# Normalised deformable convolution followed by a pooled, dynamically weighted depthwise convolution

A Trainium2 kernel in raw Bass, and a series of changes to it. Each change is traced through the code, then its result is given.

Each of eight images is cut into twelve row chunks, and every engine runs its own program over the same steps: two images unrolled, a `Fori` loop, then the tail. The sync engine issues all DMAs, among them those into the rings of SBUF buffers `xv`, `st` and `yc`, into the shifted copies `sa`, `sw`, `ya` and `yb`, and out of the ring `ot`. The tensor engine computes the offset, deformable and depthwise convolutions in PSUM and small averages and biases in `sm`; the scalar engine applies tanh, sums statistics and reads `sm`; the vector engine samples bilinearly and drains `dc`; Pool computes the normalisation scalars, scales weights and sets pads. Order between and within engines rests on counting semaphores whose wait values are computed from image and chunk numbers. `wait_apart` follows a wait on a loop value with an increment of `passed`.

## The inputs

The reference program's inputs, by name, type and shape:

~~~text
x: float32 [8, 32, 192, 192]
L0_conv_w_off: float32 [64, 32, 3, 3]
L0_conv_b_off: float32 [64]
L0_conv_w_dcn: float32 [32, 32, 3, 3]
L0_conv_b_dcn: float32 [32]
L1_conv_w1: float32 [32, 64]
L1_conv_b1: float32 [64]
L1_conv_w2: float32 [64, 288]
L1_conv_b2: float32 [288]
~~~

## The kernel

This version passes the check below.

~~~python
from contextlib import ExitStack
import numpy as np
import concourse.bass as bass
from concourse import mybir
F32 = mybir.dt.float32
BF16 = mybir.dt.bfloat16
U16 = mybir.dt.uint16
ALU = mybir.AluOpType
ACT = mybir.ActivationFunctionType
AX = mybir.AxisListType
P = 128
C = 32
G = P // C
B, H, W = 8, 192, 192
HW = H * W
WP = W + 2
NB = 4
CHUNKS = H // (G * NB)
HALF = NB // 2
N = NB * W
NH = HALF * W
BLOCKS = H // G
HID = 64
EPS = 1e-5
CNT = HW // G
STILES = 8
SW = CNT // STILES
XS, SS, CS = 3, 3, 4
ABOVE, MID, BELOW = 0, 1, 2
BANK = 512
K_AVG, K_EYE, K_CEN = slice(0, P), slice(P, P + C), slice(P + C, P + C + 6)
M_REL, M_SQ, M_LOC, V_SQ, V_LOC, DEV, DEV_SQ, V_ALL, V_EPS, D_STD = (
    slice(i, i + 1) for i in range(10))
C_XM, C_XV, C_OB, C_DB, C_YM, C_YV, C_HID, C_TAP, C_WB = 0, 1, 2, 4, 5, 6, 7, 8, 14
BANDS = [(g, o) for o in range(2) for g in range(G) if 0 <= g - o <= 2]
LOADED = 16 * (1 + 5 * len(BANDS) + 3 * G + 1)
X_STEPS, Y_STEPS = 9, 14
LERPS = 6
PADDED = 4
def x_dmas(j):
    return 3 * G
def s_dmas(j):
    return 4 + (j % SS == SS - 1 and j != CHUNKS - 1) + (j % SS == 0 and j != 0)
def ring_total(b, j, slots, dmas):
    mine = range(j % slots, CHUNKS, slots)
    return b * (16 * sum(dmas(i) for i in mine)) + 16 * sum(dmas(i) for i in mine if i <= j)
def ring_before(b, j, slots, dmas):
    return ring_total(b, j, slots, dmas) - 16 * dmas(j)
def wait(eng, sem, value):
    if not isinstance(value, int) or value > 0:
        eng.wait_ge(sem, value)
def pads_set(b, j):
    return PADDED * b + (min(j, 2) + 1 if j < CHUNKS - 1 else PADDED)
def small_base(b):
    if isinstance(b, int):
        if b == 0:
            return 3
        if b == B:
            return 7 + 9 * (B - 2) + 6
    return (b - 1) * 9 + 7
def block_kernel(nc, x, w_off, b_off, w_dcn, b_dcn, w1, b1, w2, b2, consts, out):
    with ExitStack() as ctx:
        def sb(name, shape, dt=F32):
            return ctx.enter_context(nc.sbuf_tensor(name, shape, dt))
        def sem(name):
            return ctx.enter_context(nc.semaphore(name))
        xv = [sb(f"xv{s}", [P, 3, NB, WP]) for s in range(XS)]
        nb = [sb(f"nb{s}", [P, 3, NB, W]) for s in range(2)]
        du = [sb(f"du{s}", [P, NB, W]) for s in range(2)]
        dv = [sb(f"dv{s}", [P, NB, W]) for s in range(2)]
        mu = [sb(f"mu{s}", [P, NB, W], BF16) for s in range(2)]
        mv = [sb(f"mv{s}", [P, NB, W], BF16) for s in range(2)]
        sc = [sb(f"sc{s}", [P, NB, WP]) for s in range(2)]
        sa = sb("sa", [P, SS * NB, WP])
        sw = sb("sw", [P, SS * NB, WP])
        yc = [sb(f"yc{s}", [P, NB, W]) for s in range(CS)]
        ya = sb("ya", [P, BLOCKS, WP])
        yb = sb("yb", [P, BLOCKS, WP])
        ot = [sb(f"ot{s}", [P, NB, W]) for s in range(2)]
        st = [sb(f"st{s}", [P, SW]) for s in range(2)]
        junk = sb("junk", [P, N], BF16)
        wo = sb("wo", [P, 2, 3, 2 * C])
        wos = sb("wos", [P, 2, 3, 2 * C])
        wd = sb("wd", [P, 3, 2 * C])
        wds = sb("wds", [P, 3, 2 * C])
        wy = sb("wy", [P, 3, 2 * C])
        w1r = sb("w1r", [P, HID])
        w2r = sb("w2r", [HID, 6, P])
        b2r = sb("b2r", [P, 6])
        b1c = sb("b1c", [HID, 1])
        bo = sb("bo", [P, 2])
        bd = sb("bd", [P, 1])
        kc = sb("kc", [P, P + C + 6])
        zero = sb("zero", [P, 2 * WP])
        xs1 = sb("xs1", [P, STILES])
        xs2 = sb("xs2", [P, STILES])
        ys1 = sb("ys1", [P, 2 * CHUNKS])
        ys2 = sb("ys2", [P, CHUNKS])
        xn = sb("xn", [P, 16])
        yn = sb("yn", [P, 16])
        half = sb("half", [P, 1])
        npiv = sb("npiv", [P, 1])
        mx = sb("mx", [P, 1])
        vx = sb("vx", [P, 1])
        rx = sb("rx", [P, 1])
        nmx = sb("nmx", [P, 1])
        mxs = sb("mxs", [P, 1])
        mxp = sb("mxp", [P, 1])
        nmy = sb("nmy", [P, 1])
        my = sb("my", [P, 1])
        vy = sb("vy", [P, 1])
        ry = sb("ry", [P, 1])
        my_neg = sb("my_neg", [P, 1])
        pooled = sb("pooled", [P, 1])
        hid = sb("hid", [HID, 1])
        tapr = sb("tapr", [P, 6])
        tap = sb("tap", [P, 6])
        ob = sb("ob", [P, 2])
        db = sb("db", [P, 1])
        wb = sb("wb", [P, 1])
        z = ctx.enter_context(nc.psum_tensor("z", [P, 2, 2, BANK], F32))
        dc = ctx.enter_context(nc.psum_tensor("dc", [P, 2, BANK], F32))
        dw = ctx.enter_context(nc.psum_tensor("dw", [P, BANK], F32))
        sm = ctx.enter_context(nc.psum_tensor("sm", [P, BANK], F32))
        loaded = sem("loaded")
        cleared = sem("cleared")
        x_in = [sem(f"x_in{s}") for s in range(XS)]
        st_in = [sem(f"st_in{s}") for s in range(2)]
        y_in = [sem(f"y_in{s}") for s in range(CS)]
        s_sh = [sem(f"s_sh{s}") for s in range(SS)]
        y_sh = [sem(f"y_sh{s}") for s in range(CS)]
        o_out = [sem(f"o_out{s}") for s in range(2)]
        piv = sem("piv")
        centred = sem("centred")
        bo_half = sem("bo_half")
        st_used = sem("st_used")
        x_row = sem("x_row")
        y_row = sem("y_row")
        pads = sem("pads")
        off_mm = sem("off_mm")
        z_read = sem("z_read")
        mirror = sem("mirror")
        prepped = sem("prepped")
        lerp = sem("lerp")
        x_free = sem("x_free")
        sampled = sem("sampled")
        dcn_mm = sem("dcn_mm")
        y_done = sem("y_done")
        y_sq = sem("y_sq")
        dw_mm = sem("dw_mm")
        o_done = sem("o_done")
        small = sem("small")
        small_rd = sem("small_rd")
        x_tot = sem("x_tot")
        y_tot = sem("y_tot")
        x_step = sem("x_step")
        y_step = sem("y_step")
        wo_ok = sem("wo_ok")
        wd_ok = sem("wd_ok")
        wy_ok = sem("wy_ok")
        mxs_ok = sem("mxs_ok")
        mxp_ok = sem("mxp_ok")
        nmy_ok = sem("nmy_ok")
        passed = sem("passed")
        block = ctx.enter_context(nc.Block())
        xi = x.rearrange("b c (k g) w -> b g c k w", g=G)
        oi = out.rearrange("b c (k g) w -> b g c k w", g=G)
        def wait_apart(eng, sem, value):
            if not isinstance(value, int):
                eng.wait_ge(sem, value)
                eng.sem_inc(passed, 1)
            elif value > 0:
                eng.wait_ge(sem, value)
        def cid(b, j):
            return b * CHUNKS + j
        def all_steps(eng, step):
            def image(b, last, own, nxt, prev, prev2):
                for j in range(last):
                    step(b, j, own, nxt, prev, prev2)
            image(0, CHUNKS, True, True, False, False)
            image(1, CHUNKS, True, True, True, False)
            with eng.Fori(2, B - 1) as b:
                image(b, CHUNKS, True, True, True, True)
            image(B - 1, CHUNKS, True, False, True, True)
            image(B, CHUNKS, False, False, True, True)
            image(B + 1, 2, False, False, False, True)
        def dw_at(b, j, prev, prev2):
            if j >= 2:
                return (b - 1, j - 2) if prev else None
            return (b - 2, CHUNKS - 2 + j) if prev2 else None
        def dcn_at(b, j, own, prev):
            if j >= 2:
                return [(b, j - 2)] if own else []
            if j == 0 and prev:
                return [(b - 1, CHUNKS - 2), (b - 1, CHUNKS - 1)]
            return []
        def y_at(b, j, own, prev):
            if j >= 3:
                return [(b, j - 3)] if own else []
            if j == 0 and prev:
                return [(b - 1, CHUNKS - 3)]
            if j == 1 and prev:
                return [(b - 1, CHUNKS - 2), (b - 1, CHUNKS - 1)]
            return []
        @block.sync
        def _(sp):
            def x_load(b, j):
                s, k = j % XS, j * NB
                n = cid(b, j)
                wait_apart(sp, x_free, n - XS + 1)
                pj = j - XS
                pb = b if pj >= 0 else b - 1
                if not (isinstance(pb, int) and pb < 0):
                    wait_apart(sp, y_in[pj % CS], ring_total(pb, pj % CHUNKS, CS, lambda i: 1))
                for g in range(G):
                    for v in range(3):
                        up, row = divmod(g - 1 + v, G)
                        k0, k1 = int(k + up < 0), NB - int(k + up + NB > BLOCKS)
                        sp.dma_start(xv[s][C * g:C * g + C, v, k0:k1, 1:W + 1],
                                     xi[b, row, :, k + up + k0:k + up + k1, :]).then_inc(x_in[s], 16)
            def st_load(b, i):
                wait_apart(sp, st_used, b * STILES + i - 1)
                src = x[b].rearrange("c (q r) w -> q c (r w)", q=G)
                for q in range(G):
                    sp.dma_start(st[i % 2][C * q:C * q + C, :], src[q, :, i * SW:(i + 1) * SW])\
                        .then_inc(st_in[i % 2], 16)
            def residual(b, j):
                s = j % CS
                n = cid(b, j)
                wait_apart(sp, x_in[j % XS], ring_total(b, j, XS, x_dmas))
                wait_apart(sp, y_sh[s], ring_before(b, j, CS, lambda i: 4))
                wait_apart(sp, y_sq, n - CS + 1)
                sp.dma_start(yc[s][:], xv[j % XS][:, MID, :, 1:W + 1]).then_inc(y_in[s], 16)
            def s_shift(b, j):
                n, s, k = cid(b, j), j % SS, (j % SS) * NB
                q, done = sc[j % 2], s_sh[j % SS]
                wait_apart(sp, sampled, n + 1)
                wait_apart(sp, dcn_mm, 2 * (n - 1))
                sp.dma_start(sa[C:P, k:k + NB, :], q[0:P - C, :, :]).then_inc(done, 16)
                sp.dma_start(sw[0:P - C, k:k + NB, :], q[C:P, :, :]).then_inc(done, 16)
                top, bottom = slice(0, C), slice(P - C, P)
                if s == SS - 1:
                    sp.dma_start(sa[top, k + 1:k + NB, :], q[bottom, 0:NB - 1, :]).then_inc(done, 16)
                    if j != CHUNKS - 1:
                        sp.dma_start(sa[top, 0:1, :], q[bottom, NB - 1:NB, :]).then_inc(done, 16)
                else:
                    sp.dma_start(sa[top, k + 1:k + NB + 1, :], q[bottom, :, :]).then_inc(done, 16)
                if s == 0:
                    sp.dma_start(sw[bottom, 0:NB - 1, :], q[top, 1:NB, :]).then_inc(done, 16)
                    if j != 0:
                        sp.dma_start(sw[bottom, SS * NB - 1:SS * NB, :], q[top, 0:1, :]).then_inc(done, 16)
                else:
                    sp.dma_start(sw[bottom, k - 1:k + NB - 1, :], q[top, :, :]).then_inc(done, 16)
            def y_shift(b, j):
                n, k, q, done = cid(b, j), j * NB, yc[j % CS], y_sh[j % CS]
                wait_apart(sp, y_done, 2 * (n + 1))
                nxt = j + 2 if j < CHUNKS - 1 else j + 1
                wait_apart(sp, dw_mm, 2 * (cid(b - 1, nxt)))
                sp.dma_start(ya[C:P, k:k + NB, 1:W + 1], q[0:P - C]).then_inc(done, 16)
                sp.dma_start(yb[0:P - C, k:k + NB, 1:W + 1], q[C:P]).then_inc(done, 16)
                top, bottom = slice(0, C), slice(P - C, P)
                m = NB - (j == CHUNKS - 1)
                sp.dma_start(ya[top, k + 1:k + 1 + m, 1:W + 1], q[bottom, 0:m]).then_inc(done, 16)
                m = int(j == 0)
                sp.dma_start(yb[bottom, k + m - 1:k + NB - 1, 1:W + 1], q[top, m:NB]).then_inc(done, 16)
            def store(b, j):
                n, s = cid(b, j), j % 2
                wait_apart(sp, o_done, 2 * (n + 1))
                for g in range(G):
                    sp.dma_start(oi[b, g, :, j * NB:(j + 1) * NB, :], ot[s][C * g:C * g + C])\
                        .then_inc(o_out[s], 16)
            sp.dma_start(kc[:], consts).then_inc(loaded, 16)
            for i in range(2):
                st_load(0, i)
            sp.wait_ge(cleared, 4)
            for g, o in BANDS:
                c, m, t = slice(C * g, C * g + C), slice(C * o, C * o + C), slice(3 * o, 3 * o + 3)
                for i in range(2):
                    sp.dma_start(wo[c, i, :, m], w_off[g - o, i]).then_inc(loaded, 16)
                sp.dma_start(wd[c, :, m], w_dcn[g - o]).then_inc(loaded, 16)
                sp.dma_start(w2r[:, t, c], w2[g - o]).then_inc(loaded, 16)
                sp.dma_start(b2r[c, t], b2[g - o]).then_inc(loaded, 16)
            for g in range(G):
                c = slice(C * g, C * g + C)
                sp.dma_start(bo[c, :], b_off).then_inc(loaded, 16)
                sp.dma_start(bd[c, :], b_dcn).then_inc(loaded, 16)
                sp.dma_start(w1r[c, :], w1).then_inc(loaded, 16)
            sp.dma_start(b1c[:], b1).then_inc(loaded, 16)
            x_load(0, 0)
            for i in range(2, STILES):
                st_load(0, i)
            def step(b, j, own, nxt, prev, prev2):
                if own and j < CHUNKS - 1:
                    x_load(b, j + 1)
                if nxt and j == CHUNKS - 1:
                    x_load(b + 1, 0)
                if nxt and j < STILES:
                    st_load(b + 1, j)
                if own:
                    residual(b, j)
                before = dw_at(b, j - 1, prev, prev2) if j else (
                    (b - 2, CHUNKS - 3) if prev2 else None)
                if before:
                    store(*before)
                if j:
                    if own:
                        s_shift(b, j - 1)
                elif prev:
                    s_shift(b - 1, CHUNKS - 1)
                for y in y_at(b, j, own, prev):
                    y_shift(*y)
            all_steps(sp, step)
            store(B - 1, CHUNKS - 1)
            for s in range(2):
                sp.wait_ge(o_out[s], 16 * G * B * CHUNKS // 2)
        @block.tensor
        def _(pe):
            halves = (slice(0, 2 * C), slice(2 * C, P))
            def conv(acc, weights, above, below):
                for kx in range(3):
                    for m, view in zip(halves, (above, below)):
                        last = nc.tensor.matmul(acc[m, :], weights[:, kx, :], view[:, :, kx:kx + W],
                                                start=kx == 0, stop=kx == 2)
                return last
            def offsets(b, j, i):
                n, s = cid(b, j), j % XS
                if i == 0:
                    pe.wait_ge(x_in[s], ring_total(b, j, XS, x_dmas))
                    pe.wait_ge(pads, pads_set(b, j))
                    if j == 0:
                        pe.wait_ge(wo_ok, b + 1)
                wait(pe, z_read, 2 * (n - 1) + i + 1)
                for h in range(2):
                    k = slice(HALF * h, HALF * h + HALF)
                    last = conv(z[:, i, h, 0:NH], wos[:, i], xv[s][:, ABOVE, k, :], xv[s][:, BELOW, k, :])
                last.then_inc(off_mm, 1)
            def deform(b, j, h):
                n, k = cid(b, j), (j % SS) * NB + HALF * h
                if h == 0:
                    if j == 0:
                        pe.wait_ge(wd_ok, b + 1)
                    for i in (j - 1, j, j + 1):
                        if 0 <= i < CHUNKS:
                            pe.wait_ge(s_sh[i % SS], ring_total(b, i, SS, s_dmas))
                    pe.wait_ge(sampled, cid(b, min(j + 1, CHUNKS - 1)) + 1)
                wait(pe, y_done, 2 * (n - 1) + h + 1)
                conv(dc[:, h, 0:NH], wds, sa[:, k:k + HALF, :], sw[:, k:k + HALF, :]).then_inc(dcn_mm, 1)
            def depthwise(b, j, h):
                n, k = cid(b, j), j * NB + HALF * h
                if h == 0 and j == 0:
                    pe.wait_ge(wy_ok, b + 1)
                    for i in range(CHUNKS - CS, CHUNKS):
                        pe.wait_ge(y_sh[i % CS], ring_total(b, i, CS, lambda i: 4))
                wait(pe, o_done, 2 * n + h)
                conv(dw[:, 0:NH], wy, ya[:, k:k + HALF, :], yb[:, k:k + HALF, :]).then_inc(dw_mm, 1)
            def average(col, src, count):
                wait(pe, small_rd, count)
                nc.tensor.matmul(sm[:, col:col + 1], kc[:, K_AVG], src, start=True, stop=True)\
                    .then_inc(small, 1)
            def biases(cols, sets, mean, count):
                wait(pe, small_rd, count)
                for col, weights in zip(cols, sets):
                    for kx in range(3):
                        for m in halves:
                            last = nc.tensor.matmul(sm[m, col:col + 1], weights[:, kx, :], mean,
                                                    start=kx == 0, stop=kx == 2)
                last.then_inc(small, 1)
            pe.wait_ge(loaded, LOADED)
            def x_norm_mm(b, i, base):
                pe.wait_ge(x_step, X_STEPS * b + (1, 7)[i])
                average((C_XM, C_XV)[i], (xn[:, M_LOC], xn[:, V_ALL])[i], base + i)
            x_norm_mm(0, 0, 0)
            x_norm_mm(0, 1, 0)
            pe.wait_ge(wo_ok, 1)
            biases((C_OB, C_OB + 1), (wos[:, 0], wos[:, 1]), nmx[:], 2)
            def step(b, j, own, nxt, prev, prev2):
                base = small_base(b)
                k = 4 if prev else 0
                dwc, dcs = dw_at(b, j, prev, prev2), dcn_at(b, j, own, prev)
                if own:
                    offsets(b, j, 0)
                if j == 1 and prev:
                    pe.wait_ge(y_tot, b)
                    average(C_YM, yn[:, M_LOC], base)
                if j == 10 and nxt:
                    x_norm_mm(b + 1, 0, base + k + (2 if prev else 1))
                if own:
                    offsets(b, j, 1)
                if j == 1 and prev:
                    pe.wait_ge(y_step, Y_STEPS * (b - 1) + 7)
                    average(C_YV, yn[:, V_ALL], base + 1)
                if j == 10 and nxt:
                    x_norm_mm(b + 1, 1, base + k + (2 if prev else 1))
                if j == 2 and prev:
                    pe.wait_ge(wy_ok, b)
                    biases((C_WB,), (wy,), my_neg[:], base + 4 + (1 if own else 0))
                for h in range(2):
                    if dwc:
                        depthwise(*dwc, h)
                    if j == 1 and prev and h == 0:
                        pe.wait_ge(y_step, Y_STEPS * (b - 1) + 11)
                        wait(pe, small_rd, base + 2)
                        nc.tensor.matmul(sm[0:HID, C_HID:C_HID + 1], w1r[:], pooled[:],
                                         start=True, stop=True).then_inc(small, 1)
                    for d in dcs[:1]:
                        deform(*d, h)
                for d in dcs[1:]:
                    for h in range(2):
                        deform(*d, h)
                if j == 1 and prev:
                    pe.wait_ge(small_rd, base + 3)
                    for t in range(6):
                        last = nc.tensor.matmul(sm[:, C_TAP + t:C_TAP + t + 1], w2r[:, t, :], hid[:],
                                                start=True, stop=True)
                    last.then_inc(small, 1)
                if j == 1 and own:
                    pe.wait_ge(wd_ok, b + 1)
                    biases((C_DB,), (wds,), nmx[:], base + k)
                if j == CHUNKS - 1 and nxt:
                    pe.wait_ge(wo_ok, b + 2)
                    biases((C_OB, C_OB + 1), (wos[:, 0], wos[:, 1]), nmx[:],
                           base + k + (4 if prev else 3))
            all_steps(pe, step)
        @block.scalar
        def _(act):
            def tanh(b, j):
                n, s = cid(b, j), j % 2
                for i, d in enumerate((du, dv)):
                    act.wait_ge(off_mm, 2 * n + i + 1)
                    if i == 0:
                        wait(act, sampled, n - 1)
                    nc.scalar.activation(d[s][:].rearrange("p (h k) w -> p h (k w)", h=2),
                                         z[:, i, :, 0:NH], ACT.Tanh, bias=ob[:, i:i + 1], scale=0.5)\
                        .then_inc(z_read, 1)
            def prepare(b, j):
                n, s, v = cid(b, j), j % 2, xv[j % XS]
                if j == 0:
                    nc.scalar.activation(v[0:C, ABOVE, 0, 1:W + 1], v[0:C, BELOW, 0, 1:W + 1],
                                         ACT.Copy).then_inc(mirror, 1)
                    act.wait_ge(mirror, 2 * b + 1)
                if j == CHUNKS - 1:
                    q = slice(P - C, P)
                    nc.scalar.activation(v[q, BELOW, NB - 1, 1:W + 1], v[q, ABOVE, NB - 1, 1:W + 1],
                                         ACT.Copy).then_inc(mirror, 1)
                    act.wait_ge(mirror, 2 * b + 2)
                nc.scalar.activation(nb[s][:, :, :, 1:W], v[:, :, :, 1:W], ACT.Copy)
                nc.scalar.activation(nb[s][:, :, :, 0:1], v[:, :, :, 2:3], ACT.Copy)
                act.wait_ge(z_read, 2 * n + 2)
                nc.scalar.activation(mu[s][:], du[s][:], ACT.Relu, scale=-1.0)
                nc.scalar.activation(mv[s][:], dv[s][:], ACT.Relu, scale=-1.0)
                nc.scalar.activation(du[s][:], du[s][:], ACT.Abs, scale=0.5)
                nc.scalar.activation(dv[s][:], dv[s][:], ACT.Abs, scale=0.5).then_inc(prepped, 1)
            def finish(b, j, h):
                n, s = cid(b, j), j % 2
                act.wait_ge(dw_mm, 2 * n + h + 1)
                if h == 0:
                    pj = j - 2
                    pb = b if pj >= 0 else b - 1
                    if not (isinstance(pb, int) and pb < 0):
                        act.wait_ge(o_out[s], ring_total(pb, pj % CHUNKS, 2, lambda i: G))
                nc.scalar.activation(ot[s][:, HALF * h:HALF * h + HALF, :].rearrange("p k w -> p (k w)"),
                                     dw[:, 0:NH], ACT.Identity, bias=wb[:]).then_inc(o_done, 1)
            def x_sums(b, i):
                s = i % 2
                act.wait_ge(st_in[s], b * (16 * G * STILES // 2) + 16 * G * (i // 2 + 1))
                if i == 0:
                    act.wait_ge(piv, b + 1)
                nc.scalar.activation(st[s][:], st[s][:], ACT.Identity, bias=npiv[:],
                                     accum_out=xs1[:, i:i + 1]).then_inc(centred, 1)
                act.wait_ge(centred, b * STILES + i + 1)
                nc.scalar.activation(st[s][:], st[s][:], ACT.Square,
                                     accum_out=xs2[:, i:i + 1]).then_inc(st_used, 1)
            def y_square(b, j):
                n, s = cid(b, j), j % CS
                act.wait_ge(y_done, 2 * (n + 1))
                if j == 0:
                    act.wait_ge(x_step, X_STEPS * (b + 1))
                    if not (isinstance(b, int) and b == 0):
                        act.wait_ge(y_step, Y_STEPS * (b - 1) + 1)
                    nc.scalar.activation(nmy[:], nmx[:], ACT.Copy).then_inc(nmy_ok, 1)
                    act.wait_ge(nmy_ok, b + 1)
                wait(act, y_sq, n)
                nc.scalar.activation(junk[:], yc[s][:].rearrange("p k w -> p (k w)"), ACT.Square,
                                     bias=nmy[:], accum_out=ys2[:, j:j + 1]).then_inc(y_sq, 1)
            def totals(first, second, to_first, to_second, signal):
                nc.scalar.activation(first, first, ACT.Identity, scale=1.0 / CNT, accum_out=to_first)
                nc.scalar.activation(second, second, ACT.Identity, scale=1.0 / CNT,
                                     accum_out=to_second).then_inc(signal, 1)
            def x_totals(b):
                act.wait_ge(st_used, (b + 1) * STILES)
                totals(xs1[:], xs2[:], xn[:, M_REL], xn[:, V_SQ], x_tot)
            def y_totals(b):
                act.wait_ge(y_sq, (b + 1) * CHUNKS)
                totals(ys1[:], ys2[:], yn[:, M_LOC], yn[:, V_SQ], y_tot)
            def read(dst, src, count, func=ACT.Identity, **kw):
                act.wait_ge(small, count)
                nc.scalar.activation(dst, src, func, **kw).then_inc(small_rd, 1)
            def x_norm_read(i, count):
                read((mx, vx)[i][:], sm[:, (C_XM, C_XV)[i]:(C_XM, C_XV)[i] + 1], count)
            def off_bias(count):
                act.wait_ge(small, count)
                nc.scalar.activation(ob[:, 0:1], sm[:, C_OB:C_OB + 1], ACT.Identity, bias=bo[:, 0:1], scale=0.5)
                nc.scalar.activation(ob[:, 1:2], sm[:, C_OB + 1:C_OB + 2], ACT.Identity, bias=bo[:, 1:2],
                                     scale=0.5).then_inc(small_rd, 1)
                act.wait_ge(small_rd, count)
            act.wait_ge(loaded, LOADED)
            nc.scalar.activation(bo[:], bo[:], ACT.Copy, scale=0.5).then_inc(bo_half, 1)
            act.wait_ge(bo_half, 1)
            for i in range(STILES):
                x_sums(0, i)
            x_totals(0)
            x_norm_read(0, 1)
            x_norm_read(1, 2)
            off_bias(3)
            def step(b, j, own, nxt, prev, prev2):
                base = small_base(b)
                k = 4 if prev else 0
                dwc = dw_at(b, j, prev, prev2)
                if j == 1 and prev:
                    for y in y_at(b, j, own, prev):
                        y_square(*y)
                    y_totals(b - 1)
                    read(my[:], sm[:, C_YM:C_YM + 1], base + 1)
                if own:
                    if j == 10 and nxt:
                        x_norm_read(0, base + k + (3 if prev else 2))
                    tanh(b, j)
                if j == 1 and prev:
                    read(vy[:], sm[:, C_YV:C_YV + 1], base + 2)
                if j == 10 and nxt:
                    x_norm_read(1, base + k + (4 if prev else 3))
                if j == 2 and prev:
                    read(wb[:], sm[:, C_WB:C_WB + 1], base + 5 + (1 if own else 0), bias=my[:])
                    act.wait_ge(small_rd, base + 5 + (1 if own else 0))
                if dwc:
                    finish(*dwc, 0)
                if j == 1 and prev:
                    read(hid[:], sm[0:HID, C_HID:C_HID + 1], base + 3, ACT.Relu, bias=b1c[:])
                if own:
                    prepare(b, j)
                if dwc:
                    finish(*dwc, 1)
                if j == 1 and prev:
                    read(tapr[:], sm[:, C_TAP:C_TAP + 6], base + 4)
                if j == 1 and own:
                    read(db[:], sm[:, C_DB:C_DB + 1], base + k + 1, bias=bd[:])
                if nxt and j < STILES:
                    x_sums(b + 1, j)
                    if j == STILES - 1:
                        x_totals(b + 1)
                if j != 1:
                    for y in y_at(b, j, own, prev):
                        y_square(*y)
                if j == CHUNKS - 1 and nxt:
                    off_bias(base + k + (5 if prev else 4))
            all_steps(act, step)
        @block.vector
        def _(dve):
            def evacuate(b, j, h):
                n, s = cid(b, j), j % CS
                dve.wait_ge(dcn_mm, 2 * n + h + 1)
                if h == 0:
                    dve.wait_ge(y_in[s], ring_total(b, j, CS, lambda i: 1))
                    if j == 0:
                        dve.wait_ge(small_rd, small_base(b) + (1 if isinstance(b, int) and b == 0 else 5))
                        if not (isinstance(b, int) and b == 0):
                            dve.wait_ge(y_tot, b)
                y = yc[s][:, HALF * h:HALF * h + HALF, :].rearrange("p k w -> p (k w)")
                nc.vector.scalar_tensor_tensor(out=y, in0=dc[:, h, 0:NH], scalar=db[:], in1=y,
                                               op0=ALU.add, op1=ALU.add,
                                               accum_out=ys1[:, 2 * j + h:2 * j + h + 1])\
                    .then_inc(y_done, 1)
            def sample(b, j, middle):
                n, s, v = cid(b, j), j % 2, xv[j % XS]
                at = n * LERPS
                q = nb[s]
                wait_apart(dve, prepped, n + 1)
                m3 = mu[s][:].bitcast(U16).unsqueeze(1).to_broadcast([P, 3, NB, W])
                nc.vector.copy_predicated(q[:, :, :, 1:W - 1], m3[:, :, :, 1:W - 1],
                                          v[:, :, :, 3:W + 1]).then_inc(lerp, 1)
                m1 = mv[s][:].bitcast(U16)
                wait_apart(dve, lerp, at + 1)
                nc.vector.copy_predicated(v[:, ABOVE, :, 1:W + 1], m1, v[:, BELOW, :, 1:W + 1])
                nc.vector.copy_predicated(q[:, ABOVE], m1, q[:, BELOW]).then_inc(lerp, 1)
                middle(0)
                pair = v[:, 0:2, :, 1:W + 1]
                u2 = du[s][:].unsqueeze(1).to_broadcast([P, 2, NB, W])
                dve.wait_ge(lerp, at + 2)
                nc.vector.tensor_tensor(q[:, 0:2], q[:, 0:2], pair, ALU.subtract).then_inc(lerp, 1)
                dve.wait_ge(lerp, at + 3)
                nc.vector.tensor_tensor(q[:, 0:2], q[:, 0:2], u2, ALU.mult).then_inc(lerp, 1)
                dve.wait_ge(lerp, at + 4)
                nc.vector.tensor_tensor(q[:, 0:2], q[:, 0:2], pair, ALU.add).then_inc(x_free, 1)
                middle(1)
                dve.wait_ge(x_free, n + 1)
                nc.vector.tensor_tensor(q[:, 0], q[:, 0], q[:, 1], ALU.subtract).then_inc(lerp, 1)
                dve.wait_ge(lerp, at + 5)
                nc.vector.tensor_tensor(q[:, 0], q[:, 0], dv[s][:], ALU.mult).then_inc(lerp, 1)
                if j == 0:
                    nc.vector.tensor_copy(mxs[:], mx[:]).then_inc(mxs_ok, 1)
                    dve.wait_ge(mxs_ok, b + 1)
                pj = j - 2
                pb = b if pj >= 0 else b - 1
                if not (isinstance(pb, int) and pb < 0):
                    dve.wait_ge(s_sh[pj % CHUNKS % SS], ring_total(pb, pj % CHUNKS, SS, s_dmas))
                nc.vector.tensor_scalar(sc[s][:, :, 0:WP:WP - 1], zero[:, 0:2 * NB].rearrange(
                    "p (k e) -> p k e", e=2), mxs[:], None, ALU.add)
                if j == 0:
                    wait(dve, dcn_mm, 2 * (n - 2))
                    nc.vector.tensor_scalar(sa[0:C, 0, :], zero[0:C, 0:WP], mxs[0:C], None, ALU.add)
                if j == CHUNKS - 1:
                    dve.wait_ge(dcn_mm, 2 * (n - 2))
                    nc.vector.tensor_scalar(sw[P - C:P, SS * NB - 1, :], zero[P - C:P, 0:WP],
                                            mxs[P - C:P], None, ALU.add)
                dve.wait_ge(lerp, at + 6)
                nc.vector.tensor_tensor(sc[s][:, :, 1:W + 1], q[:, 0], q[:, 1], ALU.add)\
                    .then_inc(sampled, 1)
            dve.wait_ge(cleared, 6)
            def step(b, j, own, nxt, prev, prev2):
                dcs = dcn_at(b, j, own, prev)
                def middle(i):
                    if len(dcs) == 2:
                        for h in range(2):
                            evacuate(*dcs[i], h)
                if own:
                    sample(b, j, middle)
                else:
                    middle(0)
                    middle(1)
                if len(dcs) == 1:
                    for h in range(2):
                        evacuate(*dcs[0], h)
            all_steps(dve, step)
        @block.gpsimd
        def _(pool):
            ts, tt = nc.gpsimd.tensor_scalar, nc.gpsimd.tensor_tensor
            def pivot(b):
                wait_apart(pool, st_in[0], b * (16 * G * STILES // 2) + 16 * G)
                ts(npiv[:], st[0][:, 0:1], -1.0, None, ALU.mult).then_inc(piv, 1)
            def x_norm(b, base):
                at = b * X_STEPS
                wait_apart(pool, x_tot, b + 1)
                tt(xn[:, M_LOC], xn[:, M_REL], npiv[:], ALU.subtract).then_inc(x_step, 1)
                tt(xn[:, M_SQ], xn[:, M_REL], xn[:, M_REL], ALU.mult).then_inc(x_step, 1)
                wait_apart(pool, x_step, at + 2)
                tt(xn[:, V_LOC], xn[:, V_SQ], xn[:, M_SQ], ALU.subtract).then_inc(x_step, 1)
                wait_apart(pool, small_rd, base + 1)
                ts(nmx[:], mx[:], -1.0, None, ALU.mult).then_inc(x_step, 1)
                wait_apart(pool, x_step, at + 4)
                tt(xn[:, DEV], xn[:, M_LOC], nmx[:], ALU.add).then_inc(x_step, 1)
                wait_apart(pool, x_step, at + 5)
                tt(xn[:, DEV_SQ], xn[:, DEV], xn[:, DEV], ALU.mult).then_inc(x_step, 1)
                wait_apart(pool, x_step, at + 6)
                tt(xn[:, V_ALL], xn[:, DEV_SQ], xn[:, V_LOC], ALU.add).then_inc(x_step, 1)
                wait_apart(pool, small_rd, base + 2)
                ts(xn[:, V_EPS], vx[:], EPS, None, ALU.add).then_inc(x_step, 1)
                wait_apart(pool, x_step, at + 8)
                tt(rx[:], xn[:, V_EPS], half[:], ALU.pow).then_inc(x_step, 1)
                wait_apart(pool, x_step, at + 9)
            def offset_weights(b):
                wait_apart(pool, off_mm, 2 * cid(b, 0))
                ts(wos[:], wo[:], rx[:], None, ALU.mult).then_inc(wo_ok, 1)
            def deform_weights(b):
                wait_apart(pool, dcn_mm, 2 * cid(b, 0))
                ts(wds[:], wd[:], rx[:], None, ALU.mult).then_inc(wd_ok, 1)
            def set_pads(b, j):
                n, v = cid(b, j), xv[j % XS]
                wait_apart(pool, off_mm, 2 * (n - XS + 1))
                if j == 0:
                    nc.gpsimd.tensor_copy(mxp[:], mx[:]).then_inc(mxp_ok, 1)
                    wait_apart(pool, mxp_ok, b + 1)
                if j in (0, CHUNKS - 1):
                    wait_apart(pool, x_free, n - XS + 1)
                    q, view, k = (slice(0, C), ABOVE, 0) if j == 0 else (slice(P - C, P), BELOW, NB - 1)
                    ts(v[q, view, k, 1:W + 1], zero[q, 0:W], mxp[q], None, ALU.add).then_inc(x_row, 1)
                    wait_apart(pool, x_row, 2 * b + (1 if j == 0 else 2))
                if j == CHUNKS - 1:
                    pool.sem_inc(pads, 1)
                    return
                for view in (ABOVE, BELOW):
                    last = ts(v[:, view, :, 0:WP:WP - 1],
                              zero[:, 0:2 * NB].rearrange("p (k e) -> p k e", e=2), mxp[:], None, ALU.add)
                last.then_inc(pads, 1)
            def y_norm(b, base):
                at = b * Y_STEPS
                wait_apart(pool, y_tot, b + 1)
                tt(yn[:, M_REL], yn[:, M_LOC], nmy[:], ALU.add).then_inc(y_step, 1)
                wait_apart(pool, y_step, at + 1)
                tt(yn[:, M_SQ], yn[:, M_REL], yn[:, M_REL], ALU.mult).then_inc(y_step, 1)
                wait_apart(pool, y_step, at + 2)
                tt(yn[:, V_LOC], yn[:, V_SQ], yn[:, M_SQ], ALU.subtract).then_inc(y_step, 1)
                wait_apart(pool, small_rd, base + 1)
                ts(my_neg[:], my[:], -1.0, None, ALU.mult).then_inc(y_step, 1)
                wait_apart(pool, y_step, at + 4)
                tt(yn[:, DEV], yn[:, M_LOC], my_neg[:], ALU.add).then_inc(y_step, 1)
                wait_apart(pool, y_step, at + 5)
                tt(yn[:, DEV_SQ], yn[:, DEV], yn[:, DEV], ALU.mult).then_inc(y_step, 1)
                wait_apart(pool, y_step, at + 6)
                tt(yn[:, V_ALL], yn[:, DEV_SQ], yn[:, V_LOC], ALU.add).then_inc(y_step, 1)
                wait_apart(pool, small_rd, base + 2)
                ts(yn[:, V_EPS], vy[:], EPS, None, ALU.add).then_inc(y_step, 1)
                wait_apart(pool, y_step, at + 8)
                tt(ry[:], yn[:, V_EPS], half[:], ALU.pow).then_inc(y_step, 1)
                wait_apart(pool, y_step, at + 9)
                tt(yn[:, D_STD], yn[:, DEV], ry[:], ALU.mult).then_inc(y_step, 1)
                wait_apart(pool, y_step, at + 10)
                ts(pooled[:], yn[:, D_STD], 1.0 / G, None, ALU.mult).then_inc(y_step, 1)
                wait_apart(pool, small_rd, base + 4)
                tt(tap[:], tapr[:], b2r[:], ALU.add).then_inc(y_step, 1)
                wait_apart(pool, y_step, at + 12)
                ts(tap[:], tap[:], ry[:], None, ALU.mult).then_inc(y_step, 1)
                wait_apart(pool, y_step, at + 13)
                tt(tap[:], tap[:], kc[:, K_CEN], ALU.add).then_inc(y_step, 1)
                wait_apart(pool, y_step, at + 14)
                wait_apart(pool, dw_mm, 2 * cid(b, 0))
                tt(wy[:].rearrange("p t (o c) -> p o t c", o=2),
                   kc[:, K_EYE].unsqueeze(1).unsqueeze(1).to_broadcast([P, 2, 3, C]),
                   tap[:].rearrange("p (o t) -> p o t", o=2).unsqueeze(3).to_broadcast([P, 2, 3, C]),
                   ALU.mult)
                edges = zero[:, 0:2 * BLOCKS].rearrange("p (k e) -> p k e", e=2)
                ts(ya[:, :, 0:WP:WP - 1], edges, my[:], None, ALU.add)
                ts(yb[:, :, 0:WP:WP - 1], edges, my[:], None, ALU.add).then_inc(y_row, 1)
                wait_apart(pool, y_row, 3 * b + 1)
                ts(ya[0:C, 0, 1:W + 1], zero[0:C, 0:W], my[0:C], None, ALU.add).then_inc(y_row, 1)
                wait_apart(pool, y_row, 3 * b + 2)
                q = slice(P - C, P)
                ts(yb[q, BLOCKS - 1, 1:W + 1], zero[q, 0:W], my[q], None, ALU.add).then_inc(y_row, 1)
                wait_apart(pool, y_row, 3 * b + 3)
                pool.sem_inc(wy_ok, 1)
            for tile in (wo, wd, w2r, b2r, zero):
                nc.gpsimd.memset(tile[:], 0.0).then_inc(cleared, 1)
            nc.gpsimd.memset(half[:], -0.5).then_inc(cleared, 1)
            pool.wait_ge(cleared, 6)
            pool.wait_ge(loaded, LOADED)
            pivot(0)
            x_norm(0, 0)
            set_pads(0, 0)
            offset_weights(0)
            def step(b, j, own, nxt, prev, prev2):
                base = small_base(b)
                if j == 0:
                    if nxt:
                        pivot(b + 1)
                    if own:
                        set_pads(b, 1)
                        set_pads(b, 2)
                        deform_weights(b)
                if j == 1 and prev:
                    y_norm(b - 1, base)
                if j == 9 and nxt:
                    x_norm(b + 1, base + (6 if prev else 1))
                if j == 10 and own:
                    set_pads(b, CHUNKS - 1)
                if j == 11 and nxt:
                    set_pads(b + 1, 0)
                    offset_weights(b + 1)
            all_steps(pool, step)
def kernel(x, L0_conv_w_off, L0_conv_b_off, L0_conv_w_dcn, L0_conv_b_dcn, L1_conv_w1, L1_conv_b1,
           L1_conv_w2, L1_conv_b2):
    import concourse.bacc as bacc
    from concourse.bass_utils import run_bass_kernel_spmd
    p = np.arange(P)
    consts = np.zeros((P, P + C + 6), np.float32)
    consts[:, K_AVG] = (p[:, None] % C // 2 == p[None, :] % C // 2) / (2.0 * G)
    consts[:, K_EYE] = p[:, None] % C == np.arange(C)[None, :]
    for o in range(2):
        consts[:, P + C + 3 * o + 1] = p // C - o == 1
    asc = np.ascontiguousarray
    arrays = {
        "x": asc(x),
        "w_off": asc(np.asarray(L0_conv_w_off).reshape(C, 2, C, 3, 3).transpose(3, 1, 2, 4, 0)),
        "b_off": asc(np.asarray(L0_conv_b_off).reshape(C, 2)),
        "w_dcn": asc(np.asarray(L0_conv_w_dcn).transpose(2, 1, 3, 0)),
        "b_dcn": asc(np.asarray(L0_conv_b_dcn).reshape(C, 1)),
        "w1": asc(L1_conv_w1),
        "b1": asc(np.asarray(L1_conv_b1).reshape(HID, 1)),
        "w2": asc(np.asarray(L1_conv_w2).reshape(HID, C, 3, 3).transpose(2, 0, 3, 1)),
        "b2": asc(np.asarray(L1_conv_b2).reshape(C, 3, 3).transpose(1, 0, 2)),
        "consts": consts,
    }
    nc = bacc.Bacc("TRN2", target_bir_lowering=False, num_devices=1)
    maps = {f"in_{name}": a for name, a in arrays.items()}
    args = [nc.dram_tensor(name, a.shape, mybir.dt.from_np(a.dtype), kind="ExternalInput").ap()
            for name, a in maps.items()]
    out = nc.dram_tensor("out", (B, C, H, W), F32, kind="ExternalOutput").ap()
    block_kernel(nc, *args, out)
    return run_bass_kernel_spmd(nc, [maps], core_ids=[0]).results[0]["out"]
~~~

## The check

Each version is built for the chip and then run in the instruction-level simulator with its race detector on. The run must end, and the outputs must be finite and agree with the reference within bounds. A version can fail by a data race (a PSUM bank conflict among them), a semaphore race, a deadlock, NaN or inf, wrong values, a read of memory that it has not written, or a refusal by the build. The simulator fills memory that was never written with NaN and refuses most reads of bytes that still belong to an earlier tile.

## Change 1, to the kernel above

~~~diff
--- before.py
+++ after.py
@@ -253,9 +253,9 @@
                     sp.dma_start(sw[bottom, k - 1:k + NB - 1, :], q[top, :, :]).then_inc(done, 16)
             def y_shift(b, j):
                 n, k, q, done = cid(b, j), j * NB, yc[j % CS], y_sh[j % CS]
-                wait_apart(sp, y_done, 2 * (n + 1))
+                sp.wait_ge(y_done, 2 * (n + 1))
                 nxt = j + 2 if j < CHUNKS - 1 else j + 1
-                wait_apart(sp, dw_mm, 2 * (cid(b - 1, nxt)))
+                wait(sp, dw_mm, 2 * (cid(b - 1, nxt)))
                 sp.dma_start(ya[C:P, k:k + NB, 1:W + 1], q[0:P - C]).then_inc(done, 16)
                 sp.dma_start(yb[0:P - C, k:k + NB, 1:W + 1], q[C:P]).then_inc(done, 16)
                 top, bottom = slice(0, C), slice(P - C, P)
@@ -265,7 +265,7 @@
                 sp.dma_start(yb[bottom, k + m - 1:k + NB - 1, 1:W + 1], q[top, m:NB]).then_inc(done, 16)
             def store(b, j):
                 n, s = cid(b, j), j % 2
-                wait_apart(sp, o_done, 2 * (n + 1))
+                sp.wait_ge(o_done, 2 * (n + 1))
                 for g in range(G):
                     sp.dma_start(oi[b, g, :, j * NB:(j + 1) * NB, :], ot[s][C * g:C * g + C])\
                         .then_inc(o_out[s], 16)
@@ -574,7 +574,7 @@
                 n, s, v = cid(b, j), j % 2, xv[j % XS]
                 at = n * LERPS
                 q = nb[s]
-                wait_apart(dve, prepped, n + 1)
+                dve.wait_ge(prepped, n + 1)
                 m3 = mu[s][:].bitcast(U16).unsqueeze(1).to_broadcast([P, 3, NB, W])
                 nc.vector.copy_predicated(q[:, :, :, 1:W - 1], m3[:, :, :, 1:W - 1],
                                           v[:, :, :, 3:W + 1]).then_inc(lerp, 1)
~~~

The change replaces `wait_apart` with plain waits on `y_done` and `dw_mm` in `y_shift`, on `o_done` in `store` and on `prepped` in `sample`, dropping the `passed` increments there. Two things are to be checked: whether the adjacent loop-valued waits on `y_done` and `dw_mm` both build and hold before the DMAs into `ya` and `yb`, and whether the wait on `prepped` alone orders `sample` after `prepare`.

In `y_shift` the wait on `y_done` now stands directly before the one on `dw_mm`. `offsets` already places loop-valued waits on `x_in[s]`, `pads` and `z_read` in a row, so the form builds, and no line waits on `passed`. The sync sequencer completes both waits before it issues the DMAs. `evacuate` adds two to `y_done` per chunk, so `2 * (n + 1)` covers both halves of `yc[j % CS]`. The writes reach row `k + NB`, the first of chunk `j + 1`, and `2 * (cid(b - 1, nxt))` with `nxt = j + 2` counts both depthwise reads of that chunk. For image 0 the value is never above 0, and `wait` skips it just as `wait_apart` did.

`store` waits for the two `o_done` increments of its chunk. `prepare` adds to `prepped` on its last activation, and the scalar queue is strict FIFO, so the writes of `nb`, `mu`, `mv` and `du` come before it. `tanh` has by then waited for `off_mm` at `2 * n + 2`, so the offset matmuls have finished with `v`. `n + 1` therefore covers everything `sample` reads or overwrites from `prepare`.

Verdict: it passes the check.

Result: the version passed the check.

## Change 2, to the kernel above

~~~diff
--- before.py
+++ after.py
@@ -457,12 +457,12 @@
                     pj = j - 2
                     pb = b if pj >= 0 else b - 1
                     if not (isinstance(pb, int) and pb < 0):
-                        act.wait_ge(o_out[s], ring_total(pb, pj % CHUNKS, 2, lambda i: G))
+                        act.wait_ge(o_out[s], ring_total(pb, pj % CHUNKS, 2, lambda i: 1))
                 nc.scalar.activation(ot[s][:, HALF * h:HALF * h + HALF, :].rearrange("p k w -> p (k w)"),
                                      dw[:, 0:NH], ACT.Identity, bias=wb[:]).then_inc(o_done, 1)
             def x_sums(b, i):
                 s = i % 2
-                act.wait_ge(st_in[s], b * (16 * G * STILES // 2) + 16 * G * (i // 2 + 1))
+                act.wait_ge(st_in[s], b * (16 * STILES // 2) + 16 * (i // 2 + 1))
                 if i == 0:
                     act.wait_ge(piv, b + 1)
                 nc.scalar.activation(st[s][:], st[s][:], ACT.Identity, bias=npiv[:],
~~~

The change lowers two scalar-engine wait values, counting one DMA rather than `G` per transfer: on `o_out` in `finish` and on `st_in` in `x_sums`. Two things are to be checked: whether the `o_out` value is reached only after every DMA of the earlier `store` has read `ot[s]`, and whether the `st_in` value is reached only after every DMA of `st_load` has filled `st[s]`.

`store` issues `G` = 4 DMAs per chunk, adding 64 to `o_out[s]`. `finish(0, 2, 0)` now waits for 16 instead of 64, so the count alone no longer shows that the DMAs of `store(0, 0)` have read `ot[0]`. That wait first comes up in step 4 of image 1.

`st_load` also issues four DMAs, 64 per tile. `x_sums(0, 0)` waits for `piv`, and `pivot(0)` waits for `st_in[0]` at 64, so tile 0 is whole. `x_sums(0, 1)` waits for only 16 on `st_in[1]`, but `st_load(0, 1)` precedes weight loads counted in `loaded`, which the scalar engine has awaited. Their strongly ordered increments land after its writes.

`st_load(0, 2)` refills `st[0]` once `st_used` is 1, taking `st_in[0]` from 64 to 128. `x_sums(0, 2)` waits for 16 * (2 // 2 + 1) = 32, a count that `st_load(0, 0)` passed long before. The `Identity` activation thus reads `st[0]` with none of the four new DMAs awaited, and races with their writes before the scalar engine begins its first step.

Verdict: it fails with a data race.

Result: the version failed with a data race.

~~~text
RaceCondition: Single-core race (core 0)
READ(st0) without proper synchronization with prior op WRITE(st0) that updates st_in0 to 80, but this READ only waited on st_in0 >= 64. The prior op is SDMA packets on HWDGE queue of SP (qSPDynamicHW) engines 0,1,2,3,4,5,6,7,8,9,10,11,12,13,14,15 (#64 on engine 0).
Prior Instruction I-118 :  SP DMACopy wait:S[st_used]>=1 out=[dt.float32@st0_set:[[1152, 32], [1, 1152]]] in=[dt.float32@in_x_set+2304:[[36864, 32], [1, 1152]]] queue=qSPDynamicHW mode=Copy oob_is_err=True cce_op=AluOpType.bypass single_packet=False ant_dge_precooked=True  update:S[st_in0]+=16
[cut]
~~~

## Change 3, to the kernel above

~~~diff
--- before.py
+++ after.py
@@ -579,7 +579,7 @@
                 nc.vector.copy_predicated(q[:, :, :, 1:W - 1], m3[:, :, :, 1:W - 1],
                                           v[:, :, :, 3:W + 1]).then_inc(lerp, 1)
                 m1 = mv[s][:].bitcast(U16)
-                wait_apart(dve, lerp, at + 1)
+                dve.wait_ge(lerp, at + 1)
                 nc.vector.copy_predicated(v[:, ABOVE, :, 1:W + 1], m1, v[:, BELOW, :, 1:W + 1])
                 nc.vector.copy_predicated(q[:, ABOVE], m1, q[:, BELOW]).then_inc(lerp, 1)
                 middle(0)
@@ -635,33 +635,33 @@
         def _(pool):
             ts, tt = nc.gpsimd.tensor_scalar, nc.gpsimd.tensor_tensor
             def pivot(b):
-                wait_apart(pool, st_in[0], b * (16 * G * STILES // 2) + 16 * G)
+                pool.wait_ge(st_in[0], b * (16 * G * STILES // 2) + 16 * G)
                 ts(npiv[:], st[0][:, 0:1], -1.0, None, ALU.mult).then_inc(piv, 1)
             def x_norm(b, base):
                 at = b * X_STEPS
-                wait_apart(pool, x_tot, b + 1)
+                pool.wait_ge(x_tot, b + 1)
                 tt(xn[:, M_LOC], xn[:, M_REL], npiv[:], ALU.subtract).then_inc(x_step, 1)
                 tt(xn[:, M_SQ], xn[:, M_REL], xn[:, M_REL], ALU.mult).then_inc(x_step, 1)
-                wait_apart(pool, x_step, at + 2)
+                pool.wait_ge(x_step, at + 2)
                 tt(xn[:, V_LOC], xn[:, V_SQ], xn[:, M_SQ], ALU.subtract).then_inc(x_step, 1)
-                wait_apart(pool, small_rd, base + 1)
+                pool.wait_ge(small_rd, base + 1)
                 ts(nmx[:], mx[:], -1.0, None, ALU.mult).then_inc(x_step, 1)
-                wait_apart(pool, x_step, at + 4)
+                pool.wait_ge(x_step, at + 4)
                 tt(xn[:, DEV], xn[:, M_LOC], nmx[:], ALU.add).then_inc(x_step, 1)
-                wait_apart(pool, x_step, at + 5)
+                pool.wait_ge(x_step, at + 5)
                 tt(xn[:, DEV_SQ], xn[:, DEV], xn[:, DEV], ALU.mult).then_inc(x_step, 1)
-                wait_apart(pool, x_step, at + 6)
+                pool.wait_ge(x_step, at + 6)
                 tt(xn[:, V_ALL], xn[:, DEV_SQ], xn[:, V_LOC], ALU.add).then_inc(x_step, 1)
-                wait_apart(pool, small_rd, base + 2)
+                pool.wait_ge(small_rd, base + 2)
                 ts(xn[:, V_EPS], vx[:], EPS, None, ALU.add).then_inc(x_step, 1)
-                wait_apart(pool, x_step, at + 8)
+                pool.wait_ge(x_step, at + 8)
                 tt(rx[:], xn[:, V_EPS], half[:], ALU.pow).then_inc(x_step, 1)
-                wait_apart(pool, x_step, at + 9)
+                pool.wait_ge(x_step, at + 9)
             def offset_weights(b):
-                wait_apart(pool, off_mm, 2 * cid(b, 0))
+                wait(pool, off_mm, 2 * cid(b, 0))
                 ts(wos[:], wo[:], rx[:], None, ALU.mult).then_inc(wo_ok, 1)
             def deform_weights(b):
-                wait_apart(pool, dcn_mm, 2 * cid(b, 0))
+                wait(pool, dcn_mm, 2 * cid(b, 0))
                 ts(wds[:], wd[:], rx[:], None, ALU.mult).then_inc(wd_ok, 1)
             def set_pads(b, j):
                 n, v = cid(b, j), xv[j % XS]
~~~

The change replaces `wait_apart` with plain waits for `lerp` in `sample` and throughout `pivot`, `x_norm`, `offset_weights` and `deform_weights`. Two things are to be checked: whether the closing `x_step` wait of `x_norm` and the `off_mm` wait opening the next `set_pads` may stand adjacent with loop values, and whether `wait` in `offset_weights` and `deform_weights` holds `wos` and `wds` until their earlier readers finish.

`x_norm(b + 1)` closes in step 9 with `pool.wait_ge(x_step, at + 9)`, and the next Pool line is the `off_mm` wait of `set_pads(b, CHUNKS - 1)` in step 10. Two loop-valued waits also stand side by side in `evacuate`, on `small_rd` and `y_tot`, so the build takes the pair. The ninth `x_step` increment belongs to the `pow` that writes `rx`, already issued, and `off_mm` comes from the tensor engine. The sequencer passes one wait, then the other. `passed` has no waiter, and every constant turned into `wait_ge` is at least 1, so thresholds and order stay as they were.

`wait` skips only integers of 0 or less: `offset_weights(0)` and `deform_weights(0)`, which have no earlier readers. For image `b`, `off_mm` at 24 * b counts two increments for each of twelve chunks in all earlier images. `dcn_mm` at 24 * b does the same for `deform`. The `biases` matmuls that read `wos` and `wds` are issued ahead of the image's last counted matmul, and matmuls complete in program order. Every earlier reader is finished before the weights are rewritten.

Verdict: it passes the check.

Result: the version passed the check.

## Change 4, to the kernel above

~~~diff
--- before.py
+++ after.py
@@ -379,18 +379,20 @@
                 dwc, dcs = dw_at(b, j, prev, prev2), dcn_at(b, j, own, prev)
                 if own:
                     offsets(b, j, 0)
-                if j == 1 and prev:
-                    pe.wait_ge(y_tot, b)
-                    average(C_YM, yn[:, M_LOC], base)
+                if j == 2 and prev:
+                    pe.wait_ge(small_rd, base + 3)
+                    wait(pe, small_rd, base + (4 if own else 3))
+                    for t in range(6):
+                        last = nc.tensor.matmul(sm[:, C_TAP + t:C_TAP + t + 1], w2r[:, t, :], hid[:],
+                                                start=True, stop=True)
+                    last.then_inc(small, 1)
                 if j == 10 and nxt:
                     x_norm_mm(b + 1, 0, base + k + (2 if prev else 1))
                 if own:
                     offsets(b, j, 1)
                 if j == 1 and prev:
-                    pe.wait_ge(y_step, Y_STEPS * (b - 1) + 7)
-                    average(C_YV, yn[:, V_ALL], base + 1)
-                if j == 10 and nxt:
-                    x_norm_mm(b + 1, 1, base + k + (2 if prev else 1))
+                    pe.wait_ge(y_tot, b)
+                    average(C_YM, yn[:, M_LOC], base)
                 if j == 2 and prev:
                     pe.wait_ge(wy_ok, b)
                     biases((C_WB,), (wy,), my_neg[:], base + 4 + (1 if own else 0))
@@ -398,24 +400,23 @@
                     if dwc:
                         depthwise(*dwc, h)
                     if j == 1 and prev and h == 0:
-                        pe.wait_ge(y_step, Y_STEPS * (b - 1) + 11)
-                        wait(pe, small_rd, base + 2)
-                        nc.tensor.matmul(sm[0:HID, C_HID:C_HID + 1], w1r[:], pooled[:],
-                                         start=True, stop=True).then_inc(small, 1)
+                        pe.wait_ge(y_step, Y_STEPS * (b - 1) + 7)
+                        average(C_YV, yn[:, V_ALL], base + 1)
+                    if j == 10 and nxt and h == 0:
+                        x_norm_mm(b + 1, 1, base + k + (2 if prev else 1))
                     for d in dcs[:1]:
                         deform(*d, h)
                 for d in dcs[1:]:
                     for h in range(2):
                         deform(*d, h)
                 if j == 1 and prev:
-                    pe.wait_ge(small_rd, base + 3)
-                    for t in range(6):
-                        last = nc.tensor.matmul(sm[:, C_TAP + t:C_TAP + t + 1], w2r[:, t, :], hid[:],
-                                                start=True, stop=True)
-                    last.then_inc(small, 1)
+                    pe.wait_ge(y_step, Y_STEPS * (b - 1) + 11)
+                    wait(pe, small_rd, base + 2)
+                    nc.tensor.matmul(sm[0:HID, C_HID:C_HID + 1], w1r[:], pooled[:],
+                                     start=True, stop=True).then_inc(small, 1)
                 if j == 1 and own:
                     pe.wait_ge(wd_ok, b + 1)
-                    biases((C_DB,), (wds,), nmx[:], base + k)
+                    biases((C_DB,), (wds,), nmx[:], base + (3 if prev else 0))
                 if j == CHUNKS - 1 and nxt:
                     pe.wait_ge(wo_ok, b + 2)
                     biases((C_OB, C_OB + 1), (wos[:, 0], wos[:, 1]), nmx[:],
~~~

The change moves the tensor engine's small matmuls into `sm` later in the steps, with the `C_TAP` group now issued at `j == 2`, after `C_DB`. Two things are to be checked: whether the scalar engine's `small` counts for `tapr` and `db` each name the matmul that fills the columns read, and whether the moved matmuls and the waits on `small`, `small_rd`, `off_mm` and `dw_mm` form no cycle.

At `j == 1` of image 1, `small_base(1)` is 7. The tensor engine now issues `C_YM`, `C_YV`, `C_HID` and then `C_DB`, raising `small` to 8, 9, 10 and 11. `C_TAP` follows at `j == 2` and raises it to 12. The scalar engine is unchanged: it reads `tapr` from `sm[:, C_TAP:C_TAP + 6]` once `small` reaches `base + 4` = 11, and `db` once it reaches 12. The two counts have changed places.

As for a cycle, `offsets(b, 1, 1)` needs only the `z_read` of chunk 0, so `C_YM` is reached. `C_YV` needs `y_step` 7, after the `my` read; `C_HID` needs `y_step` 11, after the `vy` read; `C_DB` needs `small_rd` at `base + 3`, after the `hid` read. Each precedes what waits on it, so no circle closes and the scalar engine arrives at its `tapr` read.

The increment to 11 comes from `C_DB`, which fills column 4. Columns 8 to 13 have no writer but the `C_TAP` group, and image 1 is its first use. Those matmuls still wait for `small_rd` at `base + 4`, which this very read supplies. The read takes PSUM that was never written.

Verdict: it reads memory that it has not written, or goes out of bounds.

Result: the version read memory that it had not written, or went out of bounds.

~~~text
RuntimeError: Attempt to read data for psum tensor sm (id: 4) accessed memory that's uninitialized
~~~
